# A change to a kernel

A Trainium2 kernel in raw Bass. Each change is traced through the code before it is run; then its result is given, and at the end why.

## The inputs

From the reference program:

~~~python
kernel_name = 'mk_gnn_ffn_d4_gnn_r8_4c58d2'
~~~

The reference program's inputs, by name, type and shape:

~~~text
x: float32 [6250, 256]
src: int32 [100000]
dst: int32 [100000]
edge_attr_64: float32 [100000, 64]
node_vec1: float32 [6250, 1]
L0_gnn_ln_gamma: float32 [256]
L0_gnn_ln_beta: float32 [256]
L0_gnn_Wq: float32 [256, 256]
L0_gnn_bq: float32 [256]
L0_gnn_Wk: float32 [256, 256]
L0_gnn_bk: float32 [256]
L0_gnn_Wv: float32 [256, 256]
L0_gnn_bv: float32 [256]
L0_gnn_Wskip: float32 [256, 256]
L0_gnn_bskip: float32 [256]
L0_ffn_gamma: float32 [256]
L0_ffn_beta: float32 [256]
L0_ffn_Wr: float32 [256, 8]
L0_ffn_br: float32 [8]
L0_ffn_W1: float32 [8, 256, 512]
L0_ffn_b1: float32 [8, 512]
L0_ffn_W2: float32 [8, 512, 256]
L0_ffn_b2: float32 [8, 256]
L1_gnn_w0: float32 [256, 256]
L1_gnn_w1: float32 [256, 256]
L1_ffn_W_gat: float32 [256, 16]
L1_ffn_att_src: float32 [4, 4]
L1_ffn_att_dst: float32 [4, 4]
L1_ffn_b_gat: float32 [16]
L1_ffn_ln_gamma: float32 [16]
L1_ffn_ln_beta: float32 [16]
L1_ffn_W1: float32 [4, 256, 512]
L1_ffn_b1: float32 [4, 512]
L1_ffn_W2: float32 [4, 512, 256]
L1_ffn_b2: float32 [4, 256]
L1_ffn_edge_index: int32 [2, 131072]
L2_gnn_W_self: float32 [256, 256]
L2_gnn_W_func: float32 [256, 256]
L2_gnn_W_att: float32 [1, 576]
L2_ffn_router_w: float32 [8, 256]
L2_ffn_w1: float32 [8, 256, 256]
L2_ffn_b1: float32 [8, 256]
L2_ffn_w2: float32 [8, 256, 256]
L2_ffn_b2: float32 [8, 256]
L3_gnn_weight: float32 [256, 256]
L3_gnn_attn_l: float32 [4, 64]
L3_gnn_attn_r: float32 [4, 64]
L3_ffn_gate_w: float32 [256, 8]
L3_ffn_gate_b: float32 [8]
L3_ffn_w1: float32 [8, 256, 1024]
L3_ffn_b1: float32 [8, 1024]
L3_ffn_w2: float32 [8, 1024, 256]
L3_ffn_b2: float32 [8, 256]
~~~

## The kernel

This version passes the check below. Parts that the changes do not touch are left out, as marked.

~~~python
from contextlib import ExitStack
import concourse.bass as bass
from concourse import mybir
F32 = mybir.dt.float32
BF16 = mybir.dt.bfloat16
I32 = mybir.dt.int32
U32 = mybir.dt.uint32
ALU = mybir.AluOpType
ACT = mybir.ActivationFunctionType
AX = mybir.AxisListType
ds = bass.ds
P = 128
N = 6250
D = 256
DC = D // P
T = -(-N // P)
LAST = N - (T - 1) * P
Q = 4
# ... lines 19 to 26 left out
    def sb(self, name, shape, dt=F32):
        return self.ctx.enter_context(self.nc.sbuf_tensor(f"{self.name}_{name}", shape, dt))
    def ps(self, name, shape, dt=F32):
        return self.ctx.enter_context(self.nc.psum_tensor(f"{self.name}_{name}", shape, dt))
    def sem(self, name):
        s = self.ctx.enter_context(self.nc.semaphore(f"{self.name}_{name}"))
        self.sems.append(s)
        return s
    gathered = []
    def gathered_sem(self, slot):
        self.sems.append(self.gathered[slot])
        return self.gathered[slot]
# ... lines 39 to 50 left out
def steps(eng, n, stages, lead=4, tail=0, unroll=2, in_order=False):
    total = n + max(lag for lag, _ in stages)
    if not in_order:
        stages = sorted(stages, key=lambda s: -s[0])
    def emit(s, slot, peeled):
        turns = [fn(s - lag, (slot - lag) % unroll) for lag, fn in stages if not peeled or 0 <= s - lag < n]
        turns = [t for t in turns if t is not None]
        while turns:
            turns = [t for t in turns if next(t, turns) is not turns]
    rounds = max(0, (n - lead - tail) // unroll)
    for s in range(min(lead, total)):
        emit(s, s % unroll, True)
    if rounds:
        with eng.Fori(0, rounds) as i:
            for k in range(unroll):
                emit(i * unroll + (lead + k), (lead + k) % unroll, False)
    for s in range(lead + unroll * rounds, total):
        emit(s, s % unroll, True)
def fixed(q):
    return isinstance(q, int)
def wait_free(eng, sem, count, q, need=1):
    if not fixed(q) or count >= need:
        eng.wait_ge(sem, count)
def bc(ap, axis, shape):
    return ap.unsqueeze(axis).to_broadcast(shape)
# ... lines 76 to 79 left out
        made = ph.sem("made")
# ... lines 81 to 105 left out
        self.tiles = -(-(self.cols + T) // (2 * Q)) * 2 * Q
        self.quads = self.tiles // Q
# ... lines 108 to 113 left out
    def __init__(self, nc, ph, L, first, n, slots=(0, 1, 2, 3), unroll=4):
        used = [q for q in range(n) if q % unroll in slots]
        assert len(slots) <= 4 and first + len(used) <= L.quads and unroll in (2, 4)
        self.L, self.first, self.n, self.slots, self.unroll = L, first, n, slots, unroll
        self.uses = [len([q for q in used if q % unroll == s]) for s in slots]
        self.rec = ph.sb("moved", [P, len(slots), 5 * Q], I32)
        self.fetched = [ph.sem(f"fetched{k}") for k in range(len(slots))]
        self.stored = [ph.gathered_sem(4 + k) for k in range(len(slots))]
        self.taken = ph.sem("move_taken")
# ... lines 123 to 161 left out
        self.parts, self.quads = parts, sum(n for _, _, n in parts)
# ... lines 163 to 165 left out
        self.taken = ph.sem("records_taken")
    def fetch(self, sp):
        at = 0
        for L, first, n in self.parts:
# ... lines 170 to 173 left out
    def landed(self, sp):
        for k in range(4):
            uses = len(range(k, self.quads, 4))
            if uses:
                sp.wait_ge(self.stored[k], 16 * Q * uses)
# ... lines 179 to 203 left out
        parts = []
        for k, L in enumerate(self.lists):
# ... lines 206 to 211 left out
    def moved(self, L):
        return self.next[self.lists.index(L)] == L.columns
def make_edges(nc, ctx, L, extra=False):
    sb = lambda n, s, dt: ctx.enter_context(nc.sbuf_tensor(f"{L.name}_{n}", s, dt))
    L.src = sb("src", [P, L.tiles], I32)
    L.dst = sb("dst", [P, L.tiles], F32)
    L.extra = sb("extra", [P, L.tiles], F32) if extra else None
    L.block = sb("block", [1, L.tiles], I32)
# ... lines 220 to 222 left out
        loaded = ph.sem("loaded")
# ... lines 224 to 238 left out
def count_edges(nc, core, L, src_d, dst_d, attr_d=None, watt_d=None, beside=None, clear=None):
    C, K, TE = L.cols, L.chunk, L.tiles
    G = C // K
# ... lines 242 to 249 left out
        W = cq * Q
        src = ph.sb("src", [P, W], I32)
        dst = ph.sb("dst", [P, W], I32)
        di = ph.sb("di", [P, W], I32)
        buck = ph.sb("buck", [P, W])
        far = ph.sb("far", [P, W])
# ... lines 256 to 260 left out
        quads = lambda ap: ap.rearrange("p (c j) -> p c j", j=Q)
# ... lines 262 to 265 left out
        at = ph.sb("at", [P, NB, C])
        same = ph.sb("same", [P, 2, G, K])
        groups = ph.sb("groups", [P, T, G + 1])
        before = ph.sb("before", [P, T, G + 1])
        keep = ph.sb("keep", [P, T, G + 1])
        base = ph.sb("base", [P, T])
# ... lines 272 to 491 left out
class Own:
    def __init__(self, eng, sem, per, base=0, most=None):
        self.eng, self.sem, self.per, self.base, self.most = eng, sem, per, base, most or per
    def at(self, q):
        self.first, self.k = q * self.per + self.base, 0
        return self
    def mark(self, ins):
        self.k += 1
        ins.then_inc(self.sem, 1)
        assert self.k <= self.most
    def wait(self):
        self.eng.wait_ge(self.sem, self.first + self.k)
    def then(self, ins):
        self.mark(ins)
        self.eng.wait_ge(self.sem, self.first + self.k)
def copy_f(dve, out, in_):
    return dve.tensor_scalar(out, in_, 1.0, None, ALU.mult)
def rows_of(table, t, a=0, b=None):
# ... lines 510 to 512 left out
        self.core = core
        self.st = ph.sb("st", [P, T, 6])
        self.half, self.mean, self.ve, self.sq = [ph.sb(k, [P, T]) for k in ("half", "mean", "ve", "sq")]
# ... lines 516 to 519 left out
        st, half, mean, ve, sq, core = self.st, self.half, self.mean, self.ve, self.sq, self.core
# ... lines 521 to 542 left out
def statistics(nc, core, inp, name, beside=None):
# ... lines 544 to 557 left out
def normalize(nc, core, out, name, add=True, measure=True, beside=None):
# ... lines 559 to 589 left out
        got, turned, copied = [ph.sem(n) for n in ("got", "turned", "copied")]
        pieces = []
        for k, (dst, w) in enumerate(parts):
# ... lines 593 to 618 left out
def project(nc, core, name, inp, nout, w_loads, w_sb=None, bias_loads=(), affine=None, add_to_x=False,
            stores=(), keep_z=None, to_sbuf=(), att=(), att_loads=(), beside=None):
    with Phase(nc, name) as ph:
        carrier = Carrier(nc, ph, beside) if beside else None
        W = w_sb if w_sb is not None else ph.sb("w", [P, DC, nout])
# ... lines 624 to 630 left out
        bias = ph.sb("bias", [P, nout]) if bias_loads else None
# ... lines 632 to 634 left out
        (loaded, z_raw, aff, z_ready, turned, zt_ready, out_done, evac, own_att, sbuf_done, xadd) = [
            ph.sem(n) for n in ("loaded", "z_raw", "affine", "z_ready", "turned", "zt_ready", "out_done", "evac",
                                "own_att", "sbuf_done", "xadd")]
        st = [ph.sem("stored0"), ph.sem("stored1")]
# ... lines 639 to 764 left out
G4 = 4
S8 = 8
def gather_quad(pool, table, ix, rows, sem):
    for j in range(Q):
        pool.indirect_dma_start(rows[:, j, :], None, table,
                                bass.IndirectOffsetOnAxis(ap=ix[:, j:j + 1], axis=0)).then_inc(sem, 16)
def blocks_of(nc, engine, L, q, tiles=Q):
    _, vals = nc.values_load_multi_w_load_instructions(L.block[0:1, ds(q * tiles, tiles)], engines=(engine,),
                                                       min_val=0, max_val=T - 1,
                                                       skip_runtime_bounds_check_because="made below T on chip")
    return vals
def edge_max(nc, core, L, name, heads, table, width, val, best, queries=None, extra=None, kept=None,
             beside=None, along=None, s_out=None):
    H, W, dot = heads, width, queries is not None
    R = table.shape[1] if along is not None else W
    with Phase(nc, name) as ph:
        ix = ph.sb("ix", [P, G4, Q], I32)
        rows = ph.sb("rows", [P, G4, Q, R])
        laid = [ph.sem(f"laid{k}") for k in range(G4)] if along is not None else None
        parts = ph.sb("parts", [P, 2, P], BF16)
        rem = ph.sb("rem", [P, 2, Q * H])
        far = ph.sb("far", [P, G4, Q, P], BF16)
        pt = ph.sb("pt", [P, 2, P], BF16)
        sel = ph.sb("sel", [P, Q * H, P], BF16)
        top = ph.sb("top", [P, Q, H])
        ptp = ph.ps("ptp", [P, P], BF16)
        mx = ph.ps("mx", [P, 4, 512])
# ... lines 792 to 796 left out
        got = [ph.gathered_sem(k) for k in range(G4)]
        s4 = ph.sb("s4", [P, S8, Q, P], BF16)
        s_stored = [ph.sem(f"s_stored{k}") for k in range(S8)] if s_out is not None else None
        minus_far = ph.sb("minus_far", [P, 1])
        if dot:
            st = ph.sb("st", [P, 2, Q, P])
            prod = ph.sb("prod", [P, Q, W])
            stp = ph.ps("stp", [P, Q, P], BF16)
# ... lines 805 to 807 left out
        with nc.Block() as block:
# ... lines 809 to 851 left out
                def index(q, slot):
                    wait_free(act, got[slot % G4], (q - slot % G4) * (16 * Q // G4), q)
                    act.copy(ix[:, slot % G4, :], L.src[:, ds(q * Q, Q)]).then_inc(ix_ready, 1)
# ... lines 855 to 870 left out
            def _(pe):
                pe.wait_ge(made, 5)
                def turn_s(q, slot):
# ... lines 874 to 887 left out
                def turn_parts(q, slot):
# ... lines 889 to 892 left out
                def spread(q, slot):
# ... lines 894 to 909 left out
                steps(pe, n, [(1, turn_s), (2, query)] * dot + [(5, turn_parts), (6, spread)], unroll=S8, lead=16,
                      in_order=True)
            @block.vector
            def _(dve):
# ... lines 914 to 916 left out
                def onehot(q, slot):
# ... lines 918 to 924 left out
                def score(q, slot):
# ... lines 926 to 943 left out
                def split(q, slot):
# ... lines 945 to 948 left out
                    hi, mid, lo = (sh(parts[:, slot % 2, k * Q * H:(k + 1) * Q * H]) for k in range(3))
# ... lines 950 to 964 left out
                def update(q, slot):
# ... lines 966 to 988 left out
def edge_sum(nc, core, L, name, acc, width, table=None, heads=0, val=None, ma=None, slope=None,
             scale=1.0, along=None, beside=None, fold=False):
    H, W = heads, width
    HA = H * (2 if slope is not None else 1)
    R = W + H
    with Phase(nc, name) as ph:
        ix = ph.sb("ix", [P, G4, Q], I32)
        assert not fold or (H == 1 and along is not None)
        rows = ph.sb("rows", [P, G4, Q, R if fold else W])
        s4 = ph.sb("s4", [P, G4 if H else S8, Q, P])
        one_set = ph.sem("one_set")
        o = ph.ps("o", [P, Q, 512])
        (ix_ready, taken, s_ready, out_done, acc_own, rows_used) = [ph.sem(n) for n in (
            "ix_ready", "taken", "s_ready", "out_done", "acc_own", "rows_used")]
        if along is None:
            got = [ph.gathered_sem(k) for k in range(G4)]
        else:
            got = [ph.sem(f"loaded{k}") for k in range(G4)]
        per_quad = 16 * Q if along is None else 16
        carrier = Carrier(nc, ph, beside) if beside else None
        if H:
            s4b = ph.sb("s4b", [P, S8, Q, P], BF16)
            st = ph.sb("st", [P, 2, Q, P], BF16)
            wr = ph.sb("weighted", [P, 2, Q, H if fold else R])
            me = ph.sb("me", [P, 2, Q, HA])
# ... lines 1014 to 1016 left out
            stp = ph.ps("stp", [P, 2, 2 * Q, P], BF16)
            mep = ph.ps("mep", [P, 2, 512])
            st_turned, st_ready, me_done, e_own, ex_ready = [ph.sem(n) for n in (
# ... lines 1020 to 1024 left out
        with nc.Block() as block:
# ... lines 1026 to 1028 left out
            if along is not None:
                @block.sync
                def _(sp):
                    def load(q, slot):
# ... lines 1033 to 1042 left out
            if along is None:
                @block.gpsimd
                def _(pool):
                    def gather(q, slot):
# ... lines 1047 to 1055 left out
            def _(act):
                def index(q, slot):
                    wait_free(act, got[slot % G4], (q - slot % G4) * (16 * Q // G4), q)
                    act.copy(ix[:, slot % G4, :], L.src[:, ds(q * Q, Q)]).then_inc(ix_ready, 1)
                def copy_st(q, slot):
# ... lines 1061 to 1063 left out
                def expo(q, slot):
# ... lines 1065 to 1069 left out
                    act.activation(wr[:, slot % 2] if fold else wr[:, slot % 2, :, W:R], e[:, slot % 2], ACT.Exp,
                                   scale=scale).then_inc(ex_ready, 1)
# ... lines 1072 to 1075 left out
                def weigh_s(q, slot):
                    act.wait_ge(ex_ready, q + 1)
                    wait_free(act, out_done, (q - 3) * Q, q)
                    for j in range(Q):
                        ins = act.activation(s4[:, slot % G4, j, :], s4b[:, slot, j, :], ACT.Identity,
                                             scale=wr[:, slot % 2, j, :])
# ... lines 1082 to 1088 left out
            def _(pe):
                def turn_s(q, slot):
                    pe.wait_ge(s_ready, q + 1)
                    wait_free(pe, st_ready, q - 1, q)
# ... lines 1093 to 1095 left out
                def maxima(q, slot):
                    b = blocks_of(nc, mybir.EngineType.PE, L, q)
                    pe.wait_ge(st_ready, q + 1)
                    wait_free(pe, e_own, (q - 1) * e_per, q)
# ... lines 1100 to 1103 left out
                    ins.then_inc(me_done, 1)
                def collect(q, slot):
                    if fold:
                        pe.wait_ge(got[slot % G4], (q - slot % G4) * (per_quad // G4) + per_quad)
# ... lines 1108 to 1111 left out
                    else:
                        pe.wait_ge(s_ready, q + 1)
                        pe.wait_ge(got[slot % G4], (q - slot % G4) * (16 * Q // G4) + 16 * Q)
                    for j in range(Q):
                        wait_free(pe, acc_own, q * Q + (j - Q + 1), q)
                        rhs = wr[:, slot % 2, j, :] if H and not fold else rows[:, slot % G4, j, :]
                        ins = pe.matmul(o[:, j, 0:R], s4[:, slot % G4 if H else slot, j, :], rhs, start=True, stop=True)
                        ins.then_inc(out_done, 1)
                if H:
# ... lines 1121 to 1123 left out
                    steps(pe, n, [(2, maxima), (1, turn_s), (6 if fold else 5, collect)], unroll=S8, lead=8,
                          in_order=True)
# ... lines 1126 to 1128 left out
            def _(dve):
                if H:
                    oe = Own(dve, e_own, e_per)
# ... lines 1132 to 1137 left out
                    hi, mid, lo = (ma_parts[:, :, k, :] for k in range(3))
# ... lines 1139 to 1143 left out
                    if fold:
                        dve.memset(rows[:, :, :, W:R], 1.0).then_inc(one_set, 1)
                def onehot(q, slot):
# ... lines 1147 to 1149 left out
                    else:
                        wait_free(dve, out_done, (q - 7) * Q, q)
                    dve.tensor_tensor((s4b if H else s4)[:, slot], bc(core.row[:], 1, [P, Q, P]),
                                      bc(L.dst[:, ds(q * Q, Q)], 2, [P, Q, P]), ALU.is_equal).then_inc(s_ready, 1)
                def exponent(q, slot):
                    if slope is None:
                        yield
                    dve.wait_ge(me_done, q + 1)
                    wait_free(dve, ex_ready, q - 1, q)
                    oe.at(q)
                    eb, mb, v = e[:, slot % 2], me[:, slot % 2], val[:, ds(q * Q, Q), :]
                    oe.mark(dve.tensor_reduce(mb, mep[:, slot % 2, 0:Q * 3 * HA]
                                              .rearrange("p (q k h) -> p q h k", q=Q, k=3), AX.X, ALU.add))
                    yield
                    oe.wait()
                    if slope is None:
                        oe.mark(dve.tensor_tensor(eb, v, mb, ALU.subtract))
                    else:
                        oe.mark(dve.tensor_tensor(eb, v, mb[:, :, H:], ALU.add))
                        yield
                        oe.wait()
                        oe.mark(dve.scalar_tensor_tensor(out=eb, in0=eb, scalar=slope, in1=eb,
                                                         op0=ALU.mult, op1=ALU.max))
                        yield
                        oe.wait()
                        oe.mark(dve.tensor_tensor(eb, eb, mb[:, :, 0:H], ALU.subtract))
                def weigh(q, slot):
                    yield
                    dve.wait_ge(ex_ready, q + 1)
                    dve.wait_ge(got[slot % G4], (q - slot % G4) * (per_quad // G4) + per_quad)
                    src = rows[:, slot % G4]
                    r = wr[:, slot % 2]
                    c = W // H
                    by_head = lambda ap: ap.rearrange("p q (h c) -> p q h c", h=H)
                    dve.tensor_tensor(by_head(r[:, :, 0:W]), by_head(src), bc(r[:, :, W:R], 3, [P, Q, H, c]),
                                      ALU.mult).then_inc(rows_used, 1)
                def add(q, slot):
                    b = blocks_of(nc, mybir.EngineType.DVE, L, q)
                    for j in range(Q):
                        dve.wait_ge(out_done, q * Q + (j + 1))
                        wait_free(dve, acc_own, q * Q + j, q)
                        a = acc[:, ds(b[j], 1), :]
                        dve.tensor_tensor(a, a, o[:, j, 0:R].unsqueeze(1), ALU.add).then_inc(acc_own, 1)
                        yield
                if H:
                    steps(dve, n, [(0, onehot), (2, exponent)] + [(4, weigh)] * (not fold)
                          + [(7 if fold else 6, add)], unroll=S8, lead=8)
# ... lines 1197 to 1256 stand in the diff
                pool.memset(sel[:], 0.0).then_inc(made, 1)
# ... lines 1258 to 1352 stand in the diff
                dve.memset(best[:], -FAR).then_inc(begun, 1)
                dve.memset(now[:, :, :, 0:1], -FAR).then_inc(begun, 1)
                dve.tensor_copy(now[:, :, :, 1:2], bc(zd, 1, [P, G, T, 1])).then_inc(begun, 1)
# ... lines 1356 to 1378 stand in the diff
                    op.mark(dve.tensor_tensor(r, v, hi, ALU.subtract))
                    yield
                    op.wait()
                    op.mark(dve.tensor_copy(mid, r))
                    yield
                    op.wait()
                    op.mark(dve.tensor_tensor(r, r, mid, ALU.subtract))
                    yield
# ... lines 1387 to 1412 stand in the diff
                    yield
                    orf.wait()
                    orf.mark(dve.scalar_tensor_tensor(out=m, in0=m, scalar=slope, in1=m, op0=ALU.mult, op1=ALU.max))
                    yield
                    orf.wait()
                    orf.mark(dve.tensor_copy(hi, now[:, g]))
                    yield
                    orf.wait()
                    orf.mark(dve.tensor_tensor(now_rest[:], now[:, g], hi, ALU.subtract))
                    yield
                    orf.wait()
                    orf.mark(dve.tensor_copy(mid, now_rest[:]))
                    yield
                    orf.wait()
                    orf.mark(dve.tensor_tensor(now_rest[:], now_rest[:], mid, ALU.subtract))
                    yield
                    orf.wait()
                    orf.mark(dve.tensor_copy(lo, now_rest[:]))
                    orf.mark(dve.tensor_tensor(drop[:, g:g + 1].unsqueeze(1), now[:, (g + G - 1) % G, ds(b[0], 1), 0:1],
# ... lines 1432 to 1441 stand in the diff
                    oe.mark(dve.tensor_tensor(eb, v, mb[:, :, 1:2], ALU.add))
                    yield
                    oe.wait()
                    oe.mark(dve.scalar_tensor_tensor(out=eb, in0=eb, scalar=slope, in1=eb, op0=ALU.mult, op1=ALU.max))
                    yield
# ... lines 1447 to 1468 stand in the diff
    assert chunks * CH == T
    with Phase(nc, name) as ph:
        width = table.shape[1] if table is not None else 0
        tb = ph.sb("tb", [P, 2, CH, width]) if table is not None else None
        v = ph.sb("v", [P, 2, CH, D]) if heads else None
        den = ph.sb("den", [P, T, 2 * heads]) if heads else None
        lone = ph.sb("lone", [P, T], U32) if select else None
        got = [ph.sem("got0"), ph.sem("got1")]
        prepared, scaled, joined, chosen, added = [ph.sem(k) for k in ("prepared", "scaled", "joined", "chosen", "added")]
        moments = Moments(core, ph)
        carrier = Carrier(nc, ph, beside) if beside else None
        with nc.Block() as block:
            if carrier:
                carrier.run(block, with_sp=table is None)
            if table is not None:
                @block.sync
                def _(sp):
                    if carrier:
                        carrier.fetch(sp)
                    for c in range(chunks):
                        if c >= 2:
                            sp.wait_ge(added, c - 1)
                        sp.dma_start(tb[:, c % 2], table[c * CH * P:(c + 1) * CH * P, :].rearrange("(t p) d -> p t d", p=P)
                                     ).then_inc(got[c % 2], 16)
                    if carrier:
                        carrier.landed(sp)
            @block.vector
            def _(dve):
# ... lines 1497 to 1505 left out
                def scale(c):
                    if c >= 2:
                        dve.wait_ge(added, c - 1)
                    if heads == 1:
                        dve.wait_ge(got[c % 2], 16 * (c // 2 + 1))
# ... lines 1511 to 1522 left out
                def join(c):
                    dve.wait_ge(got[c % 2], 16 * (c // 2 + 1))
# ... lines 1525 to 1560 left out
        sb = lambda n, s, dt=F32: ctx.enter_context(nc.sbuf_tensor(n, s, dt))
# ... lines 1562 to 1565 left out
        self.row = sb("row", [P, P])
        self.part = sb("part", [P, 1])
        self.ident_b = sb("ident_b", [P, P], BF16)
# ... lines 1569 to 1572 left out
def load_x(nc, core, x):
    with Phase(nc, "load_x") as ph:
        zeroed, got = ph.sem("zeroed"), ph.sem("got")
# ... lines 1576 to 1601 left out
def layer0_gnn(nc, core, main, unmoved, w):
    pairs = nc.dram_tensor("pairs", [T * P, 2 * D], F32).ap()
    along = nc.dram_tensor("along", [P, main.tiles, D], F32).ap()
    skip = nc.dram_tensor("skip", [T * P, D], F32).ap()
    with ExitStack() as ctx:
        sb = lambda n, s, dt=F32: ctx.enter_context(nc.sbuf_tensor(n, s, dt))
        acc = sb("l0_acc", [P, T, D + 4])
        queries = acc[:, :, 0:D]
        with nc.sbuf_tensor("l0_z", [P, T, D], F32) as z:
# ... lines 1611 to 1621 left out
        best = sb("l0_best", [P, T, 4])
        score = sb("l0_score", [P, main.tiles, 4])
        fill(nc, "l0_fill", [(best[:], -FAR)])
        edge_max(nc, core, main, "l0_max", 4, pairs, D, score, best, queries=queries,
                 beside=(*unmoved.take(main.quads // 2)[0][:2], main.quads, (0, 2)),
                 along=along)
# ... lines 1628 to 1641 left out
        sb = lambda n, s, dt=F32: ctx.enter_context(nc.sbuf_tensor(f"{name}_{n}", s, dt))
# ... lines 1643 to 1645 left out
        self.mark = sb("mark", [P, T, k])
        self.base = float(nth * MARKS)
def route(nc, core, R, logits, mode, capacity=None, beside=None):
# ... lines 1649 to 1790 left out
def dispatch(nc, core, R, z, sorted_rows):
    K, total = R.K, R.runs * S2
    with Phase(nc, f"{R.name}_put") as ph:
        rows = ph.sb("rows", [P, G4, K, D + 1])
        ix = ph.sb("ix", [P, G4, K], I32)
        staged, taken = [ph.sem(n) for n in ("staged", "taken")]
# ... lines 1797 to 1824 left out
def experts(nc, core, R, sorted_rows, by_node, w1, b1, w2, b2, act_fn, beside=None):
    E, _, HID = w1.shape
    HC = HID // P
# ... lines 1828 to 1964 left out
def combine(nc, core, R, by_node, clean=False, beside=None):
    K, CH = R.K, 7
    chunks = T // CH
    with Phase(nc, f"{R.name}_take") as ph:
        rows = ph.sb("rows", [P, 2, K, CH, D])
        got = [ph.sem("got0"), ph.sem("got1")]
        added, cleaned, weighed, consts = [ph.sem(n) for n in ("added", "cleaned", "weighed", "consts")]
        landed = 16 * K + 16 * K
# ... lines 1973 to 2064 left out
def mixture(nc, core, nth, name, logits, mode, k, z, w1, b1, w2, b2, act_fn, capacity=None, beside=(None, None, None)):
    with ExitStack() as ctx:
        R = Routing(nc, ctx, name, w1.shape[0], k, nth)
# ... lines 2068 to 2072 left out
        combine(nc, core, R, by_node, clean=capacity is not None, beside=beside[2])
def layer0_ffn(nc, core, unmoved, w):
    with ExitStack() as ctx:
        sb = lambda n, s, dt=F32: ctx.enter_context(nc.sbuf_tensor(n, s, dt))
# ... lines 2077 to 2083 left out
def layer1_gnn(nc, core, back, unmoved, w):
    feats = nc.dram_tensor("l1_feats", [T * P, D], F32).ap()
    with nc.sbuf_tensor("l1_acc", [P, T, D], F32) as acc:
# ... lines 2087 to 2092 left out
        sb = lambda n, s, dt=F32: ctx.enter_context(nc.sbuf_tensor(n, s, dt))
# ... lines 2094 to 2103 left out
        sb = lambda n, s, dt=F32: ctx.enter_context(nc.sbuf_tensor(n, s, dt))
# ... lines 2105 to 2109 left out
def gat_self(nc, core, acc, ma, own_rows):
    H, C = 4, 4
    with Phase(nc, "gat_self") as ph:
        e = ph.sb("e", [P, T, 2 * H])
        ex = ph.sb("ex", [P, T, H])
# ... lines 2115 to 2133 left out
def gat_sum(nc, core, L, acc, kept, ma, s_in, slope):
    H, W = 4, 16
    HA, R, B = 2 * H, W + H, 8
    n = L.tiles // B
    with Phase(nc, "gat_sum") as ph:
        s8 = ph.sb("s8", [P, S8, B, P], BF16)
        st = ph.sb("st", [P, 2, B, P], BF16)
        me = ph.sb("me", [P, 2, B, HA])
# ... lines 2142 to 2148 left out
        stp = ph.ps("stp", [P, 2, B, P], BF16)
        mep = ph.ps("mep", [P, 2, 512])
# ... lines 2151 to 2550 left out
~~~

## The check

Each version is built for the chip and then run in the instruction-level simulator with its race detector on. The run must end, and the outputs must be finite and agree with the reference within bounds. A version can fail by a data race, a semaphore race, a deadlock, NaN or inf, wrong values, a read of memory that it has not written, or a refusal by the build. The simulator fills memory that was never written with NaN and refuses most reads of bytes that still belong to an earlier tile.

## Change 1, to the kernel above

~~~diff
--- before.py
+++ after.py
@@ -1197,60 +1197,61 @@
                 else:
                     steps(dve, n, [(0, onehot), (3, add)], unroll=S8, lead=8)
 def edge_softmax(nc, core, L, name, table, along, acc, val, zd, slope):
-    n, U, CH, W, G = L.quads, 24, 8, D, 3
+    B, H2 = 2 * Q, 2
+    n, U, CK, W, G, R2, R3 = L.tiles // B, 12, 4, D, 3, 2, 3
     R = W + 1
-    assert n % CH == 0 and U == CH * G
+    assert n % CK == 0 and U == CK * G
     with Phase(nc, name) as ph:
-        ix = ph.sb("ix", [P, G4, Q], I32)
-        rows = ph.sb("rows", [P, G4, Q, table.shape[1]])
-        s4 = ph.sb("s4", [P, U, Q, P], BF16)
+        rows = ph.sb("rows", [P, R2, B, table.shape[1]])
+        s8 = ph.sb("s8", [P, U, B, P], BF16)
         parts = ph.sb("parts", [P, 2, P], BF16)
-        rem = ph.sb("rem", [P, 2, Q])
-        far = ph.sb("far", [P, G4, Q, P], BF16)
+        rem = ph.sb("rem", [P, 2, B])
+        far = ph.sb("far", [P, 2, B, P], BF16)
         pt = ph.sb("pt", [P, 2, P], BF16)
-        sel = ph.sb("sel", [P, Q, P], BF16)
+        sel = ph.sb("sel", [P, B, P], BF16)
         minus_far = ph.sb("minus_far", [P, 1])
-        top = ph.sb("top", [P, Q])
+        top = ph.sb("top", [P, 2, Q])
         best = ph.sb("best", [P, T, 1])
-        now = ph.sb("now", [P, G, T, 2])
-        now_parts = ph.sb("now_parts", [P, G, T, 3, 2], BF16)
-        now_rest = ph.sb("now_rest", [P, T, 2])
+        now = ph.sb("now", [P, G, T, H2])
+        now_parts = ph.sb("now_parts", [P, G, T, 3, H2], BF16)
+        now_rest = ph.sb("now_rest", [P, T, H2])
         drop = ph.sb("drop", [P, G])
         fade = ph.sb("fade", [P, G])
-        laid_rows = ph.sb("laid_rows", [P, G4, Q, R])
-        st = ph.sb("st", [P, 2, Q, P], BF16)
-        me = ph.sb("me", [P, 2, Q, 2])
-        e = ph.sb("e", [P, 2, Q, 1])
-        ex = ph.sb("ex", [P, 2, Q, 1])
-        ws = ph.sb("ws", [P, G4, Q, P])
+        laid_rows = ph.sb("laid_rows", [P, R3, B, R])
+        st = ph.sb("st", [P, 2, B, P], BF16)
+        me = ph.sb("me", [P, 2, B, H2])
+        e = ph.sb("e", [P, 2, B, 1])
+        ex = ph.sb("ex", [P, 2, B, 1])
+        ws = ph.sb("ws", [P, 2, B, P])
         BK = 3
         o = ph.ps("o", [P, BK, 512])
         mx = ph.ps("mx", [P, 2, 512])
-        stp = ph.ps("stp", [P, 2 * Q, P], BF16)
+        stp = ph.ps("stp", [P, B, P], BF16)
         ptp = ph.ps("ptp", [P, 8, P], BF16)[:, 0, :]
         mep = ph.ps("mep", [P, 512])
-        (made, ix_ready, taken, val_ready, parts_own, far_ready, pt_turned, pt_ready, mx_done, top_own, upd_own,
+        (made, taken, val_ready, parts_own, far_ready, pt_turned, pt_ready, mx_done, top_own, upd_own,
          s_ready, refreshed, fade_ready, faded, st_turned, st_ready, me_done, e_own, ex_ready, ws_ready, out_done,
          acc_own, begun) = [ph.sem(k) for k in (
-             "made", "ix_ready", "taken", "val_ready", "parts_own", "far_ready", "pt_turned", "pt_ready", "mx_done",
+             "made", "taken", "val_ready", "parts_own", "far_ready", "pt_turned", "pt_ready", "mx_done",
              "top_own", "upd_own", "s_ready", "refreshed", "fade_ready", "faded", "st_turned", "st_ready", "me_done",
              "e_own", "ex_ready", "ws_ready", "out_done", "acc_own", "begun")]
-        got = [ph.gathered_sem(k) for k in range(G4)]
-        laid = [ph.sem(f"laid{k}") for k in range(G4)]
-        loaded = [ph.sem(f"loaded{k}") for k in range(G4)]
-        landed = lambda q, slot: (q - slot % G4) * (16 * Q // G4) + 16 * Q
-        moved = lambda q, slot: (q - slot % G4) * (16 // G4) + 16
+        got = [ph.gathered_sem(k) for k in range(R2)]
+        laid = [ph.sem(f"laid{k}") for k in range(R2)]
+        loaded = [ph.sem(f"loaded{k}") for k in range(R3)]
+        whole = dict(unroll=U, lead=n + U)
         with nc.Block() as block:
             @block.sync
             def _(sp):
                 def lay(q, slot):
-                    sp.wait_ge(got[slot], landed(q, slot))
-                    sp.dma_start(along[:, ds(q * Q, Q), :], rows[:, slot, :, 0:W]).then_inc(laid[slot], 16)
+                    sp.wait_ge(got[q % R2], (q // R2 + 1) * 16 * B)
+                    sp.dma_start(along[:, q * B:(q + 1) * B, :], rows[:, q % R2, :, 0:W]).then_inc(laid[q % R2], 16)
                 def load(q, slot):
-                    sp.wait_ge(laid[slot], moved(q, slot))
-                    wait_free(sp, out_done, (q - 3) * Q, q)
-                    sp.dma_start(laid_rows[:, slot, :, 0:W], along[:, ds(q * Q, Q), :]).then_inc(loaded[slot], 16)
-                steps(sp, n, [(16, load), (3, lay)], unroll=G4, lead=20)
+                    sp.wait_ge(laid[q % R2], (q // R2 + 1) * 16)
+                    if q >= R3:
+                        sp.wait_ge(out_done, (q - R3 + 1) * B)
+                    sp.dma_start(laid_rows[:, q % R3, :, 0:W], along[:, q * B:(q + 1) * B, :]
+                                 ).then_inc(loaded[q % R3], 16)
+                steps(sp, n, [(8, load), (2, lay)], **whole)
             @block.gpsimd
             def _(pool):
                 pool.memset(minus_far[:], -FAR).then_inc(made, 1)
@@ -1258,95 +1259,111 @@
                 for k in range(3):
                     pool.wait_ge(made, k + 2)
                     pool.affine_select(out=sel[:], in_=sel[:], compare_op=ALU.not_equal, fill=1.0,
-                                       base=-k * Q, pattern=[[-1, Q], [0, P]],
+                                       base=-k * B, pattern=[[-1, B], [0, P]],
                                        channel_multiplier=1).then_inc(made, 1)
                 def gather(q, slot):
-                    wait_free(pool, val_ready, q - (G4 - 1), q)
-                    wait_free(pool, laid[slot], (q - slot) * (16 // G4), q, G4)
-                    pool.wait_ge(ix_ready, q + 1)
+                    if q >= R2:
+                        pool.wait_ge(val_ready, q - R2 + 1)
+                        pool.wait_ge(laid[q % R2], (q // R2) * 16)
                     pool.sem_inc(taken, 1)
-                    gather_quad(pool, table, ix[:, slot], rows[:, slot], got[slot])
-                steps(pool, n, [(0, gather)], unroll=G4, lead=8)
+                    for j in range(B):
+                        t = q * B + j
+                        pool.indirect_dma_start(rows[:, q % R2, j, :], None, table,
+                                                bass.IndirectOffsetOnAxis(ap=L.src[:, t:t + 1], axis=0)
+                                                ).then_inc(got[q % R2], 16)
+                steps(pool, n, [(0, gather)], **whole)
             @block.scalar
             def _(act):
-                def index(q, slot):
-                    wait_free(act, got[slot % G4], (q - slot % G4) * (16 * Q // G4), q)
-                    act.copy(ix[:, slot % G4, :], L.src[:, ds(q * Q, Q)]).then_inc(ix_ready, 1)
                 def exclude(q, slot):
                     act.wait_ge(s_ready, q + 1)
-                    wait_free(act, mx_done, (q - 3) * Q, q)
-                    act.activation(far[:, slot % G4], s4[:, slot], ACT.Identity, bias=minus_far[:],
+                    if q >= 2:
+                        act.wait_ge(mx_done, (q - 1) * B)
+                    act.activation(far[:, q % 2], s8[:, slot], ACT.Identity, bias=minus_far[:],
                                    scale=FAR).then_inc(far_ready, 1)
                 def copy_pt(q, slot):
                     act.wait_ge(pt_turned, q + 1)
-                    wait_free(act, mx_done, (q - 1) * Q, q)
-                    act.copy(pt[:, slot % 2, :], ptp).then_inc(pt_ready, 1)
+                    if q >= 2:
+                        act.wait_ge(mx_done, (q - 1) * B)
+                    act.copy(pt[:, q % 2, :], ptp).then_inc(pt_ready, 1)
                 def fading(q, slot):
-                    if slot % CH == CH - 1:
-                        act.wait_ge(refreshed, q + 1)
-                        act.activation(fade[:, slot // CH:slot // CH + 1], drop[:, slot // CH:slot // CH + 1], ACT.Exp
-                                       ).then_inc(fade_ready, CH)
+                    if q % CK == CK - 1:
+                        c = q // CK
+                        act.wait_ge(refreshed, (c + 1) * 8)
+                        act.activation(fade[:, c % G:c % G + 1], drop[:, c % G:c % G + 1], ACT.Exp).then_inc(fade_ready, 1)
                 def copy_st(q, slot):
                     act.wait_ge(st_turned, q + 1)
-                    wait_free(act, me_done, q - 1, q)
-                    act.copy(st[:, slot % 2], stp[:, 0:Q]).then_inc(st_ready, 1)
+                    if q >= 2:
+                        act.wait_ge(me_done, q - 1)
+                    act.copy(st[:, q % 2], stp[:]).then_inc(st_ready, 1)
                 def expo(q, slot):
                     act.wait_ge(e_own, (q + 1) * 4)
-                    wait_free(act, ws_ready, q - 1, q)
-                    act.activation(ex[:, slot % 2], e[:, slot % 2], ACT.Exp).then_inc(ex_ready, 1)
+                    if q >= 2:
+                        act.wait_ge(ws_ready, (q - 1) * B)
+                    act.activation(ex[:, q % 2], e[:, q % 2], ACT.Exp).then_inc(ex_ready, 1)
                 def weigh_s(q, slot):
                     act.wait_ge(ex_ready, q + 1)
-                    wait_free(act, out_done, (q - 3) * Q, q)
-                    for j in range(Q):
-                        ins = act.activation(ws[:, slot % G4, j, :], s4[:, slot, j, :], ACT.Identity,
-                                             scale=ex[:, slot % 2, j, :])
-                    ins.then_inc(ws_ready, 1)
+                    for j in range(B):
+                        if q >= 2:
+                            act.wait_ge(out_done, (q - 2) * B + j + 1)
+                        act.activation(ws[:, q % 2, j, :], s8[:, slot, j, :], ACT.Identity,
+                                       scale=ex[:, q % 2, j, :]).then_inc(ws_ready, 1)
+                        yield
                 act.wait_ge(made, 1)
-                steps(act, n, [(0, index), (3, exclude), (5, copy_pt), (9, fading), (15, copy_st), (18, expo),
-                               (19, weigh_s)], unroll=U, lead=n + U)
+                steps(act, n, [(2, exclude), (3, copy_pt), (5, fading), (8, copy_st), (10, expo), (10, weigh_s)], **whole)
             @block.tensor
             def _(pe):
                 pe.wait_ge(made, 5)
                 pe.wait_ge(begun, 5)
                 def turn_parts(q, slot):
                     pe.wait_ge(parts_own, (q + 1) * 5)
-                    wait_free(pe, pt_ready, q, q)
-                    pe.transpose(ptp, parts[:, slot % 2, :], core.ident_b[:]).then_inc(pt_turned, 1)
+                    if q:
+                        pe.wait_ge(pt_ready, q)
+                    pe.transpose(ptp, parts[:, q % 2, :], core.ident_b[:]).then_inc(pt_turned, 1)
                 def spread(q, slot):
                     pe.wait_ge(pt_ready, q + 1)
                     pe.wait_ge(far_ready, q + 1)
-                    wait_free(pe, top_own, q - 1, q)
-                    for j in range(Q):
-                        out = mx[:, slot % 2, j * P:(j + 1) * P]
-                        pe.matmul(out, far[:, slot % G4, j, :], core.ident_b[:], start=True, stop=False,
-                                  skip_group_check=True)
-                        pe.matmul(out, sel[:, j, :], pt[:, slot % 2, :], start=False, stop=True,
-                                  skip_group_check=True).then_inc(mx_done, 1)
+                    for half in range(2):
+                        if 2 * q + half >= 2:
+                            pe.wait_ge(top_own, 2 * q + half - 1)
+                        for j in range(half * Q, half * Q + Q):
+                            out = mx[:, half, (j % Q) * P:(j % Q + 1) * P]
+                            pe.matmul(out, far[:, q % 2, j, :], core.ident_b[:], start=True, stop=False,
+                                      skip_group_check=True)
+                            pe.matmul(out, sel[:, j, :], pt[:, q % 2, :], start=False, stop=True,
+                                      skip_group_check=True).then_inc(mx_done, 1)
+                        yield
                 def turn_s(q, slot):
                     pe.wait_ge(s_ready, q + 1)
-                    wait_free(pe, st_ready, q, q)
-                    for j in range(Q):
-                        ins = pe.transpose(stp[:, j, :], s4[:, slot, j, :], core.ident_b[:])
+                    if q:
+                        pe.wait_ge(st_ready, q)
+                    for j in range(B):
+                        ins = pe.transpose(stp[:, j, :], s8[:, slot, j, :], core.ident_b[:])
                     ins.then_inc(st_turned, 1)
                 def maxima(q, slot):
-                    b = blocks_of(nc, mybir.EngineType.PE, L, q)
+                    c = q // CK
+                    b = blocks_of(nc, mybir.EngineType.PE, L, q, B)
                     pe.wait_ge(st_ready, q + 1)
-                    pe.wait_ge(refreshed, q + (CH - slot % CH))
-                    wait_free(pe, e_own, q * 4, q)
-                    for j in range(Q):
-                        ins = pe.matmul(mep[:, j * 6:(j + 1) * 6], st[:, slot % 2, j, :],
-                                        now_parts[:, slot // CH, ds(b[j], 1)].rearrange("p o k h -> p (o k h)"),
+                    pe.wait_ge(refreshed, (c + 1) * 8)
+                    if q:
+                        pe.wait_ge(e_own, (q - 1) * 4 + 1)
+                    for j in range(B):
+                        ins = pe.matmul(mep[:, j * 6:(j + 1) * 6], st[:, q % 2, j, :],
+                                        now_parts[:, c % G, ds(b[j], 1)].rearrange("p o k h -> p (o k h)"),
                                         start=True, stop=True)
                     ins.then_inc(me_done, 1)
                 def collect(q, slot):
-                    pe.wait_ge(loaded[slot % G4], moved(q, slot))
-                    pe.wait_ge(ws_ready, q + 1)
-                    for j in range(Q):
-                        wait_free(pe, acc_own, q * Q + (j - BK + 1), q)
-                        pe.matmul(o[:, (slot * Q + j) % BK, 0:R], ws[:, slot % G4, j, :], laid_rows[:, slot % G4, j, :],
+                    pe.wait_ge(loaded[q % R3], (q // R3 + 1) * 16)
+                    for j in range(B):
+                        t = q * B + j
+                        pe.wait_ge(ws_ready, t + 1)
+                        if t >= BK:
+                            pe.wait_ge(acc_own, t - BK + 1)
+                        pe.matmul(o[:, t % BK, 0:R], ws[:, q % 2, j, :], laid_rows[:, q % R3, j, :],
                                   start=True, stop=True).then_inc(out_done, 1)
-                steps(pe, n, [(16, maxima), (15, turn_s), (5, turn_parts), (6, spread), (20, collect)], unroll=U,
-                      lead=n + U, in_order=True)
+                        if j % 4 == 3:
+                            yield
+                steps(pe, n, [(9, maxima), (8, turn_s), (3, turn_parts), (4, spread), (10, collect)],
+                      in_order=True, **whole)
             @block.vector
             def _(dve):
                 dve.memset(parts[:], 0.0).then_inc(begun, 1)
@@ -1356,23 +1373,24 @@
                 dve.memset(laid_rows[:, :, :, W:R], 1.0).then_inc(begun, 1)
                 dve.memset(acc[:], 0.0).then_inc(begun, 1)
                 dve.wait_ge(begun, 6)
-                op, oe, orf = Own(dve, parts_own, 5), Own(dve, e_own, 4), Own(dve, refreshed, 1, 1 - CH, CH)
+                op, oe, orf = Own(dve, parts_own, 5), Own(dve, e_own, 4), Own(dve, refreshed, 8)
                 def onehot(q, slot):
-                    wait_free(dve, ws_ready, q - (U - 1), q)
-                    dve.tensor_tensor(s4[:, slot], bc(core.row[:], 1, [P, Q, P]),
-                                      bc(L.dst[:, ds(q * Q, Q)], 2, [P, Q, P]), ALU.is_equal).then_inc(s_ready, 1)
+                    if q >= U:
+                        dve.wait_ge(ws_ready, (q - U + 1) * B)
+                    dve.tensor_tensor(s8[:, slot], bc(core.row[:], 1, [P, B, P]),
+                                      bc(L.dst[:, q * B:(q + 1) * B], 2, [P, B, P]), ALU.is_equal).then_inc(s_ready, 1)
                 def score(q, slot):
-                    dve.wait_ge(got[slot % G4], landed(q, slot))
-                    dve.tensor_tensor(val[:, ds(q * Q, Q), :], rows[:, slot % G4, :, W:W + 1],
-                                      L.extra[:, ds(q * Q, Q)].unsqueeze(2), ALU.add).then_inc(val_ready, 1)
-                    yield
+                    dve.wait_ge(got[q % R2], (q // R2 + 1) * 16 * B)
+                    dve.tensor_tensor(val[:, q * B:(q + 1) * B, :], rows[:, q % R2, :, W:W + 1],
+                                      L.extra[:, q * B:(q + 1) * B].unsqueeze(2), ALU.add).then_inc(val_ready, 1)
                 def split(q, slot):
                     dve.wait_ge(val_ready, q + 1)
                     op.at(q)
-                    v = val[:, ds(q * Q, Q), :].rearrange("p q o -> p (q o)")
-                    hi, mid, lo = (parts[:, slot % 2, k * Q:(k + 1) * Q] for k in range(3))
-                    r = rem[:, slot % 2, :]
-                    wait_free(dve, pt_turned, q - 1, q)
+                    v = val[:, q * B:(q + 1) * B, :].rearrange("p q o -> p (q o)")
+                    hi, mid, lo = (parts[:, q % 2, k * B:(k + 1) * B] for k in range(3))
+                    r = rem[:, q % 2, :]
+                    if q >= 2:
+                        dve.wait_ge(pt_turned, q - 1)
                     op.mark(copy_f(dve, hi, v))
                     yield
                     op.wait()
@@ -1387,26 +1405,33 @@
                     op.wait()
                     op.mark(dve.tensor_copy(lo, r))
                 def update(q, slot):
-                    b = blocks_of(nc, mybir.EngineType.DVE, L, q)
-                    wait_free(dve, upd_own, q * Q, q)
-                    dve.wait_ge(mx_done, q * Q + Q)
-                    dve.tensor_reduce(top[:], mx[:, slot % 2, :].rearrange("p (q k) -> p q k", q=Q), AX.X,
-                                      ALU.max).then_inc(top_own, 1)
-                    yield
-                    dve.wait_ge(top_own, q + 1)
-                    for j in range(Q):
-                        wait_free(dve, upd_own, q * Q + j, q)
-                        m = best[:, ds(b[j], 1), :]
-                        dve.tensor_tensor(m, m, top[:, j:j + 1].unsqueeze(1), ALU.max).then_inc(upd_own, 1)
+                    b = blocks_of(nc, mybir.EngineType.DVE, L, q, B)
+                    for half in range(2):
+                        dve.wait_ge(mx_done, q * B + half * Q + Q)
+                        if 2 * q + half >= 2:
+                            dve.wait_ge(upd_own, (2 * q + half - 1) * Q)
+                        dve.tensor_reduce(top[:, half], mx[:, half, :].rearrange("p (q k) -> p q k", q=Q), AX.X,
+                                          ALU.max).then_inc(top_own, 1)
                         yield
+                        dve.wait_ge(top_own, 2 * q + half + 1)
+                        for j in range(Q):
+                            t = q * B + half * Q + j
+                            if t:
+                                dve.wait_ge(upd_own, t)
+                            m = best[:, ds(b[half * Q + j], 1), :]
+                            dve.tensor_tensor(m, m, top[:, half, j:j + 1].unsqueeze(1), ALU.max).then_inc(upd_own, 1)
+                            yield
                 def refresh(q, slot):
-                    if slot % CH < CH - 1:
+                    if q % CK < CK - 1:
                         return
-                    g = slot // CH
-                    b = blocks_of(nc, mybir.EngineType.DVE, L, q - (CH - 1))
-                    dve.wait_ge(upd_own, (q + 1) * Q)
-                    wait_free(dve, me_done, q - (U - 1), q)
-                    orf.at(q)
+                    c = q // CK
+                    g = c % G
+                    b = blocks_of(nc, mybir.EngineType.DVE, L, q - (CK - 1), B)
+                    dve.wait_ge(upd_own, (q + 1) * B)
+                    if c >= G:
+                        dve.wait_ge(me_done, (c - G + 1) * CK)
+                        dve.wait_ge(fade_ready, c - G + 1)
+                    orf.at(c)
                     m = now[:, g, :, 0:1]
                     hi, mid, lo = (now_parts[:, g, :, k, :] for k in range(3))
                     orf.mark(dve.tensor_tensor(m, best[:], now[:, g, :, 1:2], ALU.add))
@@ -1432,10 +1457,11 @@
                                                now[:, g, ds(b[0], 1), 0:1], ALU.subtract))
                 def exponent(q, slot):
                     dve.wait_ge(me_done, q + 1)
-                    wait_free(dve, ex_ready, q - 1, q)
+                    if q >= 2:
+                        dve.wait_ge(ex_ready, q - 1)
                     oe.at(q)
-                    eb, mb, v = e[:, slot % 2], me[:, slot % 2], val[:, ds(q * Q, Q), :]
-                    oe.mark(dve.tensor_reduce(mb, mep[:, 0:Q * 6].rearrange("p (q k h) -> p q h k", q=Q, k=3),
+                    eb, mb, v = e[:, q % 2], me[:, q % 2], val[:, q * B:(q + 1) * B, :]
+                    oe.mark(dve.tensor_reduce(mb, mep[:, 0:B * 6].rearrange("p (q k h) -> p q h k", q=B, k=3),
                                               AX.X, ALU.add))
                     yield
                     oe.wait()
@@ -1447,22 +1473,26 @@
                     oe.wait()
                     oe.mark(dve.tensor_tensor(eb, eb, mb[:, :, 0:1], ALU.subtract))
                 def add(q, slot):
-                    b = blocks_of(nc, mybir.EngineType.DVE, L, q)
-                    if slot % CH == 0:
-                        g = slot // CH
-                        dve.wait_ge(fade_ready, q + CH)
-                        wait_free(dve, acc_own, q * Q, q)
+                    b = blocks_of(nc, mybir.EngineType.DVE, L, q, B)
+                    if q % CK == 0:
+                        g = q // CK % G
+                        dve.wait_ge(fade_ready, q // CK + 1)
+                        if q:
+                            dve.wait_ge(acc_own, q * B)
                         a = acc[:, ds(b[0], 1), :]
-                        dve.tensor_scalar(a, a, fade[:, g:g + 1], None, ALU.mult).then_inc(faded, CH)
-                    dve.wait_ge(faded, q + (CH - slot % CH))
-                    for j in range(Q):
-                        dve.wait_ge(out_done, q * Q + (j + 1))
-                        wait_free(dve, acc_own, q * Q + j, q)
+                        dve.tensor_scalar(a, a, fade[:, g:g + 1], None, ALU.mult).then_inc(faded, 1)
+                        yield
+                    dve.wait_ge(faded, q // CK + 1)
+                    for j in range(B):
+                        t = q * B + j
+                        dve.wait_ge(out_done, t + 1)
+                        if t:
+                            dve.wait_ge(acc_own, t)
                         a = acc[:, ds(b[j], 1), :]
-                        dve.tensor_tensor(a, a, o[:, (slot * Q + j) % BK, 0:R].unsqueeze(1), ALU.add).then_inc(acc_own, 1)
+                        dve.tensor_tensor(a, a, o[:, t % BK, 0:R].unsqueeze(1), ALU.add).then_inc(acc_own, 1)
                         yield
-                steps(dve, n, [(0, onehot), (3, score), (4, split), (7, update), (8, refresh), (16, exponent),
-                               (21, add)], unroll=U, lead=n + U)
+                steps(dve, n, [(0, onehot), (2, score), (2, split), (4, update), (5, refresh), (9, exponent),
+                               (10, add)], **whole)
 def finish_gnn(nc, core, name, acc, heads, table=None, select=False, beside=None):
     W, CH = D, 7
     chunks = T // CH
~~~

### Trace

1. The diff in order.
- Header: B=8, n=L.tiles//8, U=12, CK=4, R2=2, R3=3. The `ix` ring and `ix_ready` go. `rows`, `s8`, `far`, `laid_rows`, `st`, `ws`, `sel`, `rem`, `top` take new shapes. PSUM: `o`, `mx`, `stp`, `ptp`, `mep`.
- sync: `lay` lag 2, `load` lag 8; rings mod 2 and mod 3.
- gpsimd: `sel` has B columns; the gather indexes `L.src` directly.
- scalar: `index` goes; new lags; `weigh_s` yields and increments `ws_ready` per tile.
- tensor: `spread` in two halves; `collect` per tile; both yield.
- vector: counts per 8 tiles, `update` in halves, `refreshed` 8 per chunk, `faded` 1 per chunk, `score` loses its yield.

2. Space. `s8` is 12·8·128·2 = 24576 bytes, as `s4` was at 24·4·128·2. `far`, `rows` and `ws` keep their sizes. `laid_rows` goes from 16448 to 24672, `st` from 2048 to 4096, `sel` from 1024 to 2048; `ix` leaves. Growth is about 11 KiB, and the live total cannot be formed because outer allocations are left out. PSUM: `o` 3 banks, `mx` 2, `stp` 8·128·2 = 2048 bytes so 1, `ptp` 1, `mep` 1: eight banks, which is what the Trainium skill's PSUM page gives per partition. `mep` uses 48 columns. This leaves PSUM settled and SBUF open.

3. Loop driver. With `lead = n + U` and the largest lag 10, `min(lead, total)` is n+10, `rounds` is `max(0, (n - (n+12)) // 12)` = 0, and the last range is empty. Every q is a Python integer and slot is q % 12. `U == CK * G` is 12 == 12. `n % 4 == 0` asks tiles % 32 == 0, exactly what the old `n % 8` asked.

4. Gather. `L.src` is I32, made by an earlier phase and not written here. Does gather 2 overrun `rows[:, 0]`? It waits `val_ready` 1 and `laid[0]` 16, so score 0 and lay 0 are complete. Score 0 waited `got[0]` 128, so gather 2's increments cannot mix with gather 0's. For q=7: `val_ready` 6, `laid[1]` 48. That closes the ring.

5. Lay and load. `load(3)` waits `laid[1]` 32 and `out_done` 8, so the matmuls of q=0 have read `laid_rows[:, 0]`. They themselves waited `loaded[0]` 16, so each loaded semaphore has one transfer in flight. Column W is the memset, `begun` 5, awaited by PE. No overlap.

6. `sel` and `parts`. Part k sits in columns k·8 to k·8+7, and after the transpose on those partitions. The select puts 1 where p − j − 8k = 0, 24 partitions in all. `made` reaches 5. The indices agree.

7. Refresh. The marks are: add, slope, hi, rest, mid, rest, lo, drop, eight in all. `Own(dve, refreshed, 8)` with `orf.at(c)` gives first = 8c. `maxima` and `fading` wait 8(c+1). For c=3, `me_done` 4 and `fade_ready` 1 release `now_parts[0]` and `drop[0]`. maxima(4c) runs at step 4c+9 and refresh at 4c+8. Counts match.

8. How `emit` orders a step. Functions without a `yield` emit while the list is built; those with one emit afterwards, one piece per turn. On scalar, stages sort by lag descending: expo, weigh_s, copy_st, fading, copy_pt, exclude. Only `weigh_s` has a yield. The emitted order in step s is therefore expo(s−10), copy_st(s−8), fading(s−5), copy_pt(s−3), exclude(s−2), then all of weigh_s(s−10). On tensor, `in_order=True` with `[(9, maxima), (8, turn_s), (3, turn_parts), (4, spread), (10, collect)]` gives maxima, turn_s, turn_parts; then spread half 0, collect tiles 0–3, spread half 1, collect tiles 4–7.

9. Question: can scalar's `exclude` and tensor's `collect` wait on each other within a step? `exclude(q)` has `act.wait_ge(mx_done, (q - 1) * B)`, which is all of spread(q−2). In step s that is spread(s−4), both halves, the very spread tensor emits in step s. `collect(s-10)` has `pe.wait_ge(ws_ready, t + 1)`, which is served only by weigh_s(s−10), emitted after exclude(s−2).

10. Numbers before the meeting. Step 4: exclude(2) waits `mx_done` 8, which is spread(0), emitted in tensor step 4. No collect exists yet, so both halves go out and it passes. Step 9: exclude(7) waits 48 = spread(5) complete, emitted in tensor step 9 with no collect. It passes.

11. Step 10, tensor: maxima(1), turn_s(2), turn_parts(7). Then spread(6) half 0 takes `mx_done` from 48 to 52 and yields. Collect(0) waits `loaded[0]` 16, then for t=0 `ws_ready` ≥ 1. Spread(6) half 1, which would bring `mx_done` to 56, stands behind that wait on the same queue.
Step 10, scalar: expo(0), copy_st(2), fading(5) (5 % 4 is 1, nothing), copy_pt(7) waiting `mx_done` 48, which holds. Then exclude(8) waits `mx_done` ≥ (8−1)·8 = 56. weigh_s(0), the first source of `ws_ready`, stands behind it.

12. Does anything else move either count? `mx_done` is incremented only in `spread`, four times per half, and `ws_ready` only in `weigh_s`. Earlier steps give 6·8 = 48 and 0. Scalar had no weigh_s before step 10, since its lag is 10. Each engine's instructions wait in program order; the Trainium skill's TensorE page allows only LDWEIGHTS to move ahead of matmuls, which does not carry spread's matmuls over a semaphore wait. Tensor holds at 52 needing `ws_ready` 1; scalar holds at `ws_ready` 0 needing 56. The cycle is closed on every schedule, provided q=8 exists. n is at least (cols + 49)/8, a multiple of 4; cols beyond 15 gives n ≥ 12. A graph of 6250 nodes with 49 blocks would have to carry under about 2000 edges to escape.

13. The remaining places. `update`: the reduce of half h for q waits `mx_done` 8q+4h+4, and spread half h waits `top_own` 2q+h−1, the reduce of the same bank for q−1. `mep`: maxima(q) waits `e_own` 4(q−1)+1, the tensor_reduce of q−1. `o`: t % 3 with `acc_own` t−2 frees the bank. `ws[:, q % 2, j]` waits `out_done` (q−2)·8+j+1. `add`'s fade waits count one per chunk. These hold.

14. Weighing. The SBUF total cannot be confirmed and is only a possible refusal. No data or semaphore race turned up. The cycle between exclude(8), weigh_s(0), collect(0) and spread(6) half 1 is certain once the phase runs, in its first eleven steps. The forecast is a deadlock.

Verdict before the run: it deadlocks (chance of passing: 3 in 100).

### Result

The version deadlocked.

~~~text
DeadlockException: Deadlock detected!
simulate(): machine quiescent with 29 timeline(s) still parked — deadlock:
  core 0 I-34650: parked on SemWait { wait: SyncWait { sync_type: semaphore, id: 224, ant_name: Some("l2_edges_out_done"), wait_mode: sem_ge_imm, wait_value: Some(8), wait_reg: None }, receive_overhead_ns: 0 }
  core 0 I-35452: parked on SemWait { wait: SyncWait { sync_type: semaphore, id: 173, ant_name: Some("l2_edges_val_ready"), wait_mode: sem_ge_imm, wait_value: Some(10), wait_reg: None }, receive_overhead_ns: 8 }
  core 0 I-38021: parked on SemWait { wait: SyncWait { sync_type: semaphore, id: 153, ant_name: Some("l2_edges_mx_done"), wait_mode: sem_ge_imm, wait_value: Some(56), wait_reg: None }, receive_overhead_ns: 8 }
[cut]
~~~

## Trying a fix

Step 11 found it: `mx_done` 56 is exclude(8). `out_done` 8 is load(3), `val_ready` 10 is gather(11), both downstream; the rest is cut. Ahead of `weigh_s(s-10)`, scalar must not wait for work that stands behind `collect(s-10)`'s wait. `fading` slips likewise: fading(7), before weigh_s(2), awaits refresh(7), behind add(2). Both lags must grow.

~~~diff
--- before.py
+++ after.py
@@ -1310,5 +1310,5 @@
                         yield
                 act.wait_ge(made, 1)
-                steps(act, n, [(2, exclude), (3, copy_pt), (5, fading), (8, copy_st), (10, expo), (10, weigh_s)], **whole)
+                steps(act, n, [(3, exclude), (3, copy_pt), (6, fading), (8, copy_st), (10, expo), (10, weigh_s)], **whole)
             @block.tensor
             def _(pe):
~~~

At lag 3, exclude(s-3) needs spread(s-5) from tensor step s-1, and still precedes spread(s-3) by a step. At lag 6, fading(s-6) needs refresh(s-6) from vector step s-1, yet serves add(s-10), which needs at most fading(s-7). Remaining waits go to earlier steps or to tensor's pieces before collect. No count or size changes. The risk is a value or race fault that the deadlock hid. Chance of passing: 88 in 100.

The patched version passed the check.

The pass confirms that the two lags together remove the deadlock; neither ran alone, so the `fading` cycle rests on the code, and the patched version was not run on a chip. It cures: all waits stay. It gives up one step of lead for `exclude` and for `fading`. "Both lags must grow" is too strong: by the code, deleting the `yield` in `weigh_s` would put it ahead of both.

## Why change 1 failed

The rule comes from the code: a wait holds everything later on its queue, so no stage ahead of `weigh_s(s-10)` may wait for work that stands behind `collect(s-10)`'s wait for that same `weigh_s(s-10)`.

In the earlier passing kernel `spread`, `collect` and `weigh_s` had no `yield`, so all of a `spread` preceded `collect` on tensor.

The second cycle goes through a third queue. Vector serves the generators in turn, largest lag first, so `add(s-10)` waits for `collect(s-10)` before `refresh(s-5)` gets its first piece. A `fading` of the same lag as `refresh`, emitted ahead of `weigh_s`, closes three queues into a ring. Before the change the lags were 8 and 9, so `fading` needed only a `refresh` of the step before.

A chip would hang too; the Trainium skill's page on debugging hangs names unsatisfiable semaphore waits as a cause.

The trace in hindsight. The forecast was right. Steps 8 to 11 decided it: the emission order, then the count that `exclude(8)` needs against the one that tensor can reach.

The trace missed a second cycle. Step 8 lists `fading(s−5)` ahead of `weigh_s(s-10)`, and step 7 checks its counts, but no step asks where `refresh(s-5)` stands on vector. It would bind in step 12, after the first deadlock.

Step 3 says "`min(lead, total)` is n+10" for the driver as a whole. That holds for scalar, tensor and vector; sync, with largest lag 8, gives n+8, and gpsimd, with lag 0, gives n. The deadlock does not depend on it.

Step 12's "under about 2000 edges" rested on left-out lines about how edges fill `cols`; the message shows that q = 8 exists. Step 2 left the SBUF total open; the patched version passed, so space does not stop it.

To carry over. When a `yield` is put into stages that share an in-order queue, or their lags are changed, write out the new emission order of one full step on each engine, and check that no wait needs an increment that stands, directly or through a third queue, behind another engine's wait for something this queue emits only later. Do it at the first step in which the largest lag becomes active, here step 10, and again at the first later step in which a once-per-chunk stage acts, here step 12.
